# A change to a kernel

A Trainium2 kernel in raw Bass. Each change is traced through the code before it is run; then its result is given, and at the end why.

## The kernel

This version passes the check below. Parts that the changes do not touch are left out, as marked.

~~~python
import concourse.bass as bass
from concourse import mybir
from contextlib import ExitStack
import math
def gnn_kernel(nc, x, src, dst, etype, ew, bases, w_comp, h_bias, W1, b1, out):
    f32, bf16, f16 = mybir.dt.float32, mybir.dt.bfloat16, mybir.dt.float16
    i32, u32, u16 = mybir.dt.int32, mybir.dt.uint32, mybir.dt.uint16
    ALU = mybir.AluOpType
    ACT = mybir.ActivationFunctionType
    AX = mybir.AxisListType
    P = 128
    N, D = x.shape
    E = src.shape[0]
    R, NB = w_comp.shape
    FT = D // P
    NT = -(-N // P)
    XROWS = [min(P, N - P * i) for i in range(NT)]
    EP, EC = 125, E // 125
    assert EP * EC == E
    ECUT = [(0, 112), (112, EP)]
    PAD_DST = float(1 << 20)
    EPS = 1e-5
    HUP = 2.0 ** 11
    ZDOWN = 2.0 ** -27
    FAC = 4096.0
    TN = 64
    HA = NT // 2
    NTI = 2 * NT
    PORDER = [5, 4, 6, 9, 3, 7, 2, 8, 1, 0]
    PAIR = [(2 * p, NTI - 1 - 2 * p) for p in range(NT)]
    PAIR_OF = [t // 2 if t % 2 == 0 else (NTI - 1 - t) // 2 for t in range(NTI)]
    TORDER = [t for p in PORDER for t in sorted(PAIR[p])]
    TROWS = [min(TN, N - TN * t) for t in range(NTI)]
    ROWS = [TN + TROWS[b] for a, b in PAIR]
    assert all(TROWS[a] == TN for a, b in PAIR)
    COL = [0] * NT
    for n, i in enumerate(sorted(range(NT), key=lambda i: -ROWS[i])):
        COL[i] = P * n
    def tile_col(t):
        return COL[PAIR_OF[t]] + TN * (t % 2)
    def halves(i):
        return [(TN * t, TROWS[t], TN * (t % 2)) for t in PAIR[i]]
    def share(i):
        lo, hi = (math.sqrt(min(TN * k, N) / N) for k in (i, i + 1))
        return hi - lo
    SLOTS = [-(-int(E * share(i) + 2.0 * math.sqrt(E * share(i) * (1 - share(i)))) // P) for i in TORDER]
    WIN = [min(TN, 3 + math.ceil(1.2 * P * 2 * math.sqrt(N * min(TN * (i + 1), N)) / E)) for i in TORDER]
    S0 = [sum(SLOTS[:r]) for r in range(NTI)]
    SL = sum(SLOTS)
    LAST = [S0[r] + SLOTS[r] - 1 for r in range(NTI)]
    TILE_AT = [r for r in range(NTI) for _ in range(SLOTS[r])]
    C0 = -(-SL // P)
    SLP = C0 * P
    REP = 14
    WMAX = max(WIN)
    UN = 8
    ROW = 2 * D + P
    BQ = 4
    BATCHES = [(s, min(BQ, S0[r] + SLOTS[r] - s), r) for r in range(NTI) for s in range(S0[r], S0[r] + SLOTS[r], BQ)]
    BATCH_AT = [n for n, (s, k, r) in enumerate(BATCHES) for _ in range(k)]
    SRING = 3
    WPACK, WBITS, WLOAD = 4, 6, 6
    assert TN <= 1 << WBITS
    VB = 8
    VN = SLP // VB
    NVAL = -(-SL // VB)
    VEARLY = 3
    SLV = NVAL * VB
    rec_d = nc.dram_tensor("edge_records", [E + P, 4], f32, kind="Internal").ap()
    tab0_d = nc.dram_tensor("rows_layer0", [N, ROW], f16, kind="Internal").ap()
    xbase_d = nc.dram_tensor("x_base", [N, D], f32, kind="Internal").ap()
    x1_d = nc.dram_tensor("x_layer1", [N, D], f32, kind="Internal").ap()
    cext_d = nc.dram_tensor("counts_any_order", [2, P, NT * N], f16, kind="Internal").ap()
    ctx = ExitStack()
    with ctx:
        def sb(name, shape, dt):
            return ctx.enter_context(nc.sbuf_tensor(name, shape, dt))
        def sem(name):
            return ctx.enter_context(nc.semaphore(name))
# ... lines 80 to 87 left out
        oh_r = gath_flat.bitcast(bf16).rearrange("p (k d) -> p k d", k=UN)[:, :, 2 * D:ROW]
        room_c = sb("room_c", [P, NT * N // 2], f32)
        C = room_c[:, :].bitcast(f16).rearrange("p (a d) -> p a d", a=NT)
# ... lines 91 to 108 left out
        oh_ad = sb("oh_ad", [P, SRING, BQ, HA * WMAX], bf16)
# ... lines 110 to 116 left out
        ones = sb("ones", [P, P], f32)
# ... lines 118 to 130 left out
        SQ_EW, SQ_WC, SQ_W, SQ_B, SQ_BASE, NSQ = 0, 1, 2, 3, 4, 4 + NB
# ... lines 132 to 135 left out
        SC_V, SC_W, SC_U, SC_BASE, NSC = range(5)
# ... lines 137 to 142 left out
        def carve(words, at=0):
            state = [at]
            def take(dt, n):
                a = state[0]
                state[0] += n if dt in (f32, i32, u32) else -(-n // 2)
                assert state[0] <= words.shape[1], (state[0], words.shape)
                return words[:, a:state[0]].bitcast(dt)
            return take
# ... lines 151 to 153 left out
        TZ = 5
# ... lines 155 to 181 left out
        squares = val[:, :, :].rearrange("p t b -> p (t b)")
        junk = squares[:, SLV * NB - FT * D // 2:].bitcast(bf16)
        take_v = carve(squares[:, 0:SLV * NB - FT * D // 2], VEARLY * VB * NB)
        side_f, tile_f = take_v(f32, SLV), take_v(f32, SLV)
        tile_s = take_v(u32, SLV)
        take_g = carve(gath_flat.bitcast(f32))
        viol = take_g(f32, EC)[0:EP, :]
        rec_w = take_g(f32, EC * 4)
        rec = rec_w[0:EP, :].rearrange("p (c k) -> p c k", k=4)
        row_f, same, pack_f = rec_w[0:1, 0:SLP], rec_w[0:1, SLP:2 * SLP], rec_w[0:1, 2 * SLP:2 * SLP + SLP // WPACK]
        take_g = carve(gath_flat.bitcast(f32), 5 * ROW // 2)
        win_c, valid, dloc_f, code_f = (take_g(f32, SLV) for _ in range(4))
        have, ok3 = take_g(f32, 1), take_g(f32, 3)
        ok = take_g(f32, 1)
        PS = ctx.enter_context(nc.psum_tensor("PS", [P, 8, D], f32))
        CB, PB, MB, IB = 4, 5, 6, 7
        iota_n = PS[:, IB, 0:P]
        def table_of(i):
            return table_z[0:XROWS[i], i, :, :] if i < TZ else table_c[0:XROWS[i], i - TZ, :, :]
        def zbank(f):
            return PS[:, f, :].rearrange("p (b n) -> p b n", n=TN)
        NV = 20
        STEPS = [[] for _ in range(SL + NV)]
        PROD = [[] for _ in range(SL + NV)]
        NM = 3 * NB * FT
        SQ_SETUP, SC_AT, BS_AT, WT_AT = 3, 11, 15, 38
        for r in range(NTI):
            STEPS[LAST[r]].append(("flush", r))
            STEPS[LAST[r] + (3 if r + 1 < NTI else 1)].append(("own", r))
        for n in range(NB):
            STEPS[BS_AT + 5 * n // 2].append(("bsplit", n))
# ... lines 213 to 215 left out
        STEPS[SC_AT].append(("largest", 0))
        STEPS[SC_AT + 2].append(("scale", 0))
        for f in range(FT):
            STEPS[WT_AT + f].append(("wt", f))
        for v in range(VEARLY, NVAL):
            STEPS[VB * v - 22].append(("types", v))
            STEPS[VB * v - 19].append(("look", v))
        STEPS[SL + 1].append(("deg", 0))
        def place_products():
            GATHER, LAND, FREE, READY, RESERVE, FIRST = 5.8, 12.0, 26.0, 15.0, 26, 34
            def edge_units(s):
                return 12 * (NB * WIN[TILE_AT[s]] / D + 0.02) + 0.4
            t_pe = t_g = 0.0
            t_done, t_free, t_ready, t_last = [], 0.0, {}, 0.0
            extra = [0.0] * (SL + NV)
            q = m = 0
            ends = {}
            for s in range(SL):
                r = TILE_AT[s]
                t_g = max(t_g, t_done[s - UN] + 2.0 if s >= UN else 0.0) + GATHER
                t_pe = max(t_pe, t_g + LAND, t_free if s == S0[r] else 0.0) + edge_units(s)
                t_done.append(t_pe)
                if s == LAST[r]:
                    t_free = t_pe + FREE
                    if r % 2:
                        t_ready[r // 2] = t_pe + READY
                t_pe += extra[s]
                if s + 1 == SL:
# ... lines 244 to 299 left out
        VEND = max(s for s, ss in enumerate(STEPS) if ss or PROD[s]) + 1
        SHARED = []
# ... lines 302 to 322 left out
        s_xbase = sem("s_xbase")
        s_ohlt = sem("s_ohlt")
        s_cntmm = sem("s_cntmm")
        s_offs = sem("s_offs")
        s_padr = sem("s_padr")
        s_loc = sem("s_loc")
        s_slotmm = sem("s_slotmm")
        s_tr = sem("s_tr")
        s_have = sem("s_have")
        s_okmm = sem("s_okmm")
        s_flag = sem("s_flag")
        s_srcs = sem("s_srcs")
        s_cols = sem("s_cols")
        s_sq0 = sem("s_sq0")
        s_zero_sq = sem("s_zero_sq")
        s_sqt = [sem("s_sqt0"), sem("s_sqt1")]
        s_sqd = [sem("s_sqd0"), sem("s_sqd1")]
        s_sqall = [sem("s_sqall0"), sem("s_sqall1")]
        s_sqread = sem("s_sqread")
# ... lines 342 to 353 left out
        s_valf = sem("s_valf")
        s_valhi = sem("s_valhi")
        s_val = sem("s_val")
        s_gathered = [sem(f"s_gathered{k}") for k in range(UN)]
        s_used = sem("s_used")
        s_mask = sem("s_mask")
        s_sel = sem("s_sel")
        s_hi = sem("s_hi")
        s_lo = sem("s_lo")
        s_zero = sem("s_zero")
        s_ci = sem("s_ci")
        s_cand = sem("s_cand")
        s_cst = sem("s_cst")
        s_own = sem("s_own")
        s_degp = sem("s_degp")
        s_deg = sem("s_deg")
        s_prod = sem("s_prod")
        s_sqb = sem("s_sqb")
        s_bhi = sem("s_bhi")
# ... lines 373 to 418 left out
        s_any_zero = sem("s_any_zero")
        block = ctx.enter_context(nc.Block())
        def shared_free(eng, use):
            n = SHARED.index(use)
            kind, k = SHARED[n - 1] if n else ("first", 0)
            if kind == "types":
                eng.wait_ge(s_oht, k + 1)
            elif kind == "look":
                eng.wait_ge(s_valf, k + 1)
            elif kind == "turn":
                eng.wait_ge(s_hlo, k + 1)
            elif kind == "proj":
                eng.wait_ge(s_ub, k + 1)
            elif kind == "wt":
                eng.wait_ge(s_wlo, k + 1)
            elif kind == "largest":
                eng.wait_ge(s_sqd[1], 1)
            else:
                eng.wait_ge(s_sqread, 1 if kind == "first" else 2)
        UHOME = {PORDER[q]: (zt_words[0][:, D * q:D * (q + 1)] if q < 8 else
                             gath_flat[:, 2 * D * (q - 8):2 * D * (q - 7)].bitcast(f32)) for q in range(NT)}
        def u_part(i, s):
            return UHOME[i].bitcast(f16)[:, D * s:D * (s + 1)]
        def out_tmp(i):
            return room_b[:, D * (i % 8):D * (i % 8 + 1)]
# ... lines 444 to 464 left out
        def final(i):
            return u_t[:, i, :] if i != PORDER[-1] else x1_t[:, (NT - 1) % 2, :]
        FBANK = [(0, 1, 2, 3, 4, 5, 6, 7)[j % 8] for j in range(NT)]
        BEGUN = 5
# ... lines 469 to 476 left out
            def load_base(n):
                sp.dma_start(base_in[:, n + 2, :, :], bases[n, :, :].rearrange("(f p) o -> p f o", p=P)).then_inc(s_bin[n], 16)
# ... lines 479 to 513 left out
            def load_x(q):
                for d, n, p in halves(PORDER[q]):
                    sp.dma_start(x1_t[p:p + n, q % 2, :], xbase_d[d:d + n, :]).then_inc(s_xb[q % 2], 16)
# ... lines 517 to 545 left out
        def _(pool):
# ... lines 547 to 551 left out
            g.memset(past[:, 1:2], PAD_DST).then_inc(s_rec, 1)
            for r, i in enumerate(TORDER):
                before = TORDER[r - 1] if r else None
                g.memset(start_v[:, r:r + 1], float(S0[r]))
                g.memset(d_base[:, r:r + 1], float(TN * i - (TN * before if r else 0)))
                g.memset(d_win[:, r:r + 1], float(WIN[r] - (WIN[r - 1] if r else 0)))
            for r in range(NTI):
                last = g.memset(win_c[:, S0[r]:S0[r] + SLOTS[r] if r + 1 < NTI else SLV], float(WIN[r]))
            last.then_inc(s_iota, 1)
            pool.wait_ge(s_rec_out, 48)
            pool.wait_ge(s_offs, 1)
            for c in range(C0):
                pool.indirect_dma_start(
                    out=padr[:, c, :, :].rearrange("p e k -> p (e k)"), out_offset=None, in_=rec_d[:, :],
                    in_offset=bass.IndirectOffsetOnAxis(ap=offs[:, c:c + 1], axis=0)).then_inc(s_padr, 16)
            pool.wait_ge(s_tab0, 16 * (NT + 3))
            pool.wait_ge(s_flag, 1)
            any_order = pool.value_load(flag[0:1, 0:1], min_val=0, max_val=1)
            with pool.If(any_order > 0):
                with pool.Fori(0, EC) as j:
                    pool.wait_ge(s_any_v, j * 8 + 5)
                    pool.nop(nofuse=True)
                    pool.indirect_dma_start(
                        out=gath[0:EP, 0, :], out_offset=None, in_=tab0_d[:, :],
# ... lines 576 to 581 left out
            def gather(s):
                if s >= UN:
                    pool.wait_ge(s_used, s - UN + 1)
                pool.indirect_dma_start(
                    out=gath[:, s % UN, :], out_offset=None, in_=tab0_d[:, :],
                    in_offset=bass.IndirectOffsetOnAxis(ap=srcs[:, s:s + 1], axis=0)).then_inc(s_gathered[s % UN], 16)
            pool.wait_ge(s_srcs, 1)
            for s in range(SL):
# ... lines 590 to 593 left out
        def _(act):
# ... lines 595 to 613 left out
            for lo, hi in ECUT:
                act.dma_start(rec_d[0:E, :].rearrange("(p c) k -> p (c k)", p=EP)[lo:hi, :], rec_w[lo:hi, :]).then_inc(s_rec_out, 16)
            act.dma_start(rec_d[E:E + P, :], past).then_inc(s_rec_out, 16)
            act.wait_ge(s_zero_sq, 1)
# ... lines 618 to 622 left out
            def high(i):
                act.wait_ge(s_h0, i + 1)
                a.copy(table_of(i)[:, 0, :], x_in[0:XROWS[i], i, :]).then_inc(s_h0hi, 1)
# ... lines 626 to 632 left out
            def val_hi(v):
                act.wait_ge(s_valf, v + 1)
                a.copy(val_parts[:, VB * v:VB * (v + 1), :, 1], val_f[:, v % 2, :, :]).then_inc(s_valhi, 1)
            def clear(bank, done):
                a.copy(PS[:, bank, :], zeros[:, 0:1].to_broadcast([P, D])).then_inc(done, 1)
            def squares_of(n):
                if n < NB:
                    act.wait_ge(s_bin[n], 16)
                    t, k = base_in[:, n + 2, :, :].rearrange("p f o -> p (f o)"), SQ_BASE + n
                else:
                    act.wait_ge(s_win, 16)
                    t, k = w_in.rearrange("p c i -> p (c i)"), SQ_W
                if n:
                    act.wait_ge(s_sqb, n)
                a.activation(junk, t, ACT.Square, accum_out=sq[:, k:k + 1]).then_inc(s_sqb, 1)
            for v in range(VEARLY):
                val_hi(v)
            act.wait_ge(s_sqt[0], 1)
            for n in range(SQ_SETUP):
                squares_of(n)
            act.wait_ge(s_flag, 1)
            for bank in range(FT + 1):
                clear(bank, s_zero)
            any_order = act.value_load(flag[0:1, 0:1], min_val=0, max_val=1)
            with act.If(any_order > 0):
                with act.Fori(0, EC) as j:
                    for h in range(2):
                        act.wait_ge(s_any_z, j * 2 + (h + 1))
                        act.nop(nofuse=True)
                        for f in range(FT):
                            a.copy(any_zt[:, f, :, TN * h:TN * (h + 1)], zbank(f)).then_inc(s_any_zc, 1)
                    act.wait_ge(s_any_p, j + 1)
                    act.nop(nofuse=True)
                    a.copy(any_msg, PS[0:EP, PB, :]).then_inc(s_any_msg, 1)
                act.wait_ge(s_any_xi, 1)
                for bank in range(FT):
                    clear(bank, s_any_zero)
                act.wait_ge(s_any_out, 96 * NT)
            act.wait_ge(s_tab0, 16 * (NT + 3))
            act.dma_start(w_in, W1.rearrange("(c p) i -> p c i", p=P)).then_inc(s_win, 16)
            def flush(r):
                i, q, h = TORDER[r], r // 2, TORDER[r] % 2
                n, at = TROWS[i], tile_col(i)
                if r % 2 == 0 and q >= 2:
                    act.wait_ge(s_prod, q - 1)
                if r == 2:
                    act.wait_ge(s_blo, NB)
                act.wait_ge(s_used, LAST[r] + 1)
                for f in range(FT):
                    a.activation(zt[q % 2][:, 0, f, :, TN * h:TN * (h + 1)], zbank(f), ACT.Copy, scale=ZDOWN).then_inc(s_hi, 1)
                for f in range(FT):
                    act.wait_ge(s_lo, FT * r + f + 1)
                    clear(f, s_zero)
                act.wait_ge(s_ci, r + 1)
                clear(CB, s_zero)
                act.wait_ge(s_cand, r + 1)
                for k in range(2):
                    a.copy(C[:, HA * k:HA * (k + 1), at:at + n],
                           c_i[:, k, :].rearrange("p (a d) -> p a d", d=TN)[:, :, 0:n]).then_inc(s_cst, 1)
            def split_base(n):
                if n == 0:
                    act.wait_ge(s_scaled, 1)
                if n >= 2:
                    act.wait_ge(s_blo, n - 1)
                a.activation(base_hl[:, n, 0, :, :], base_in[:, n + 2, :, :], ACT.Copy,
                             scale=scale[:, SC_BASE:SC_BASE + 1]).then_inc(s_bhi, 1)
            def split_w(f):
                act.wait_ge(s_wtr, f + 1)
                a.activation(w1t[:, 0, f, :], PS[:, MB, :], ACT.Copy, scale=scale[:, SC_W:SC_W + 1]).then_inc(s_whi, 1)
            def normalise(q):
                r = ROWS[PORDER[q]]
                act.wait_ge(s_stat1, q + 1)
                a.activation(rstd[0:r, q:q + 1], mv[0:r, q, 1:2], ACT.Sqrt, bias=eps_t[0:r, :]).then_inc(s_sd1, 1)
                act.wait_ge(s_nmr1, q + 1)
                if q:
                    act.wait_ge(s_htr, q)
                a.activation(h_t[0:r, :], x1_t[0:r, q % 2, :], ACT.Relu, bias=nmr[0:r, q:q + 1],
                             scale=rstd[0:r, q:q + 1]).then_inc(s_h1, 1)
            def turned(q):
                r = ROWS[PORDER[q]]
                act.wait_ge(s_htr, q + 1)
                if q:
                    act.wait_ge(s_u, q)
                a.copy(hT_t[:, 0, :, 0:r], PS[:, MB, :].rearrange("p (f n) -> p f n", f=FT)[:, :, 0:r]).then_inc(s_hhi, 1)
            def scaled_u(q):
                i = PORDER[q]
                r = ROWS[i]
                if q == 0:
                    act.wait_ge(s_dis, 1)
                    act.wait_ge(s_prod, NT - 1)
                act.wait_ge(s_ub, q + 1)
                a.activation(u_part(i, 0)[0:r, :], u_t[0:r, i, :], ACT.Copy, scale=dis_up[0:r, i:i + 1]).then_inc(s_uhi, 1)
# ... lines 725 to 754 left out
        def _(dve):
            v = nc.vector
            chain = [0]
            def link(ins):
                ins.then_inc(s_link, 1)
                chain[0] += 1
                dve.wait_ge(s_link, chain[0])
# ... lines 762 to 771 left out
            link(v.tensor_copy(part_f[:, :], part_i))
            v.tensor_scalar(ident[:, :], iota_f[:, :], part_f[:, :], None, ALU.is_equal).then_inc(s_ident, 1)
            for s in range(2):
                for h in range(2):
                    there = slice(TN * h, TN * (h + 1))
                    v.tensor_scalar(ident_fac[there, s, :], iota_f[there, :], part_f[there, :], 1.0 if s == h else FAC,
                                    ALU.is_equal, ALU.mult).then_inc(s_ident_fac, 1)
            v.tensor_scalar(iota_n, iota_f[:, :], 1.0, None, ALU.add)
            dve.wait_ge(s_edst, 32)
            link(v.tensor_scalar(t_i, e_dst, TN.bit_length() - 1, None, ALU.logical_shift_right))
            link(v.tensor_copy(ga, t_i))
            for r, i in enumerate(TORDER):
                v.tensor_scalar(oh_lt[:, r, :], ga, float(i), None, ALU.is_lt).then_inc(s_ohlt, 1)
            dve.wait_ge(s_iota, 4)
            for c in range(C0):
# ... lines 787 to 794 left out
            def moments0(i):
                r = XROWS[i]
                dve.wait_ge(s_xin[i], 16)
                link(v.bn_stats(stats[0:r, :], x_in[0:r, i, :]))
                link(v.bn_aggr(mv[0:r, i, :], stats[0:r, :]))
# ... lines 800 to 816 left out
            dve.wait_ge(s_wc, 64)
            v.tensor_reduce(sq[:, SQ_WC:SQ_WC + 1], wc, AX.X, ALU.max, apply_absolute_value=True).then_inc(s_sq0, 1)
            dve.wait_ge(s_sd0, 1)
            link(v.reciprocal(rstd[:, :], rstd[:, :]))
# ... lines 821 to 830 left out
            for c in range(C0):
                v.tensor_scalar(padr[:, c, :, 1], padr[:, c, :, 1], bw_f[:, c:c + 1], None, ALU.subtract).then_inc(s_loc, 1)
            for c in range(C0):
                v.tensor_copy(typ16[:, c, :], padr[:, c, :, 2]).then_inc(s_loc, 1)
            def low(i):
                dve.wait_ge(s_h0hi, i + 1)
                t = table_of(i)
                v.tensor_tensor(t[:, 1, :], x_in[0:XROWS[i], i, :], t[:, 0, :], ALU.subtract).then_inc(s_h0lo, 1)
            def columns_max(n):
                dve.wait_ge(s_sqt[n], 1)
                link(v.tensor_reduce(sq_max[0:NSQ, :], PS[0:NSQ, MB, 0:P], AX.X, ALU.max))
                v.tensor_scalar(sq_diag[0:NSQ, :], ident[0:NSQ, 0:NSQ], sq_max[0:NSQ, :], None, ALU.mult).then_inc(s_sqd[n], 1)
            def columns_read(n):
                dve.wait_ge(s_sqall[n], 1)
                v.tensor_copy(sq_all[:, :], PS[:, MB, 0:NSQ]).then_inc(s_sqread, 1)
                dve.wait_ge(s_sqread, n + 1)
# ... lines 847 to 854 left out
            for s in range(3):
                part = wparts[:, s, :].rearrange("p (t b) -> p t b", b=NB)
                if s < 2:
                    link(v.tensor_copy(part, wblk))
                    link(v.tensor_tensor(wblk, wblk, part, ALU.subtract))
                else:
                    v.tensor_copy(part, wblk).then_inc(s_wparts, 1)
            dve.wait_ge(s_slotmm, 1)
            begins = PS[0:1, CB, 0:SLP].rearrange("p (g k) -> p g k", k=WPACK)
            link(v.tensor_copy(pack_f, begins[:, :, WPACK - 1]))
            for k in reversed(range(WPACK - 1)):
                there = pack_f if k else slots[0:1, :]
                link(v.scalar_tensor_tensor(there, pack_f, float(1 << WBITS), begins[:, :, k], ALU.mult, ALU.add))
            link(v.tensor_copy(row_f, PS[0:1, PB, 0:SLP]))
            low(0)
            v.tensor_tensor(same[:, 0:SL - REP], row_f[:, REP:SL], row_f[:, 0:SL - REP], ALU.is_equal)
            dve.wait_ge(s_tr, 1)
            link(v.tensor_copy(dloc_f, PS[:, 1, 0:SLV]))
            v.reduce_sum(same[:, SL:SL + 1], same[:, 0:SL - REP], AX.X)
            link(v.tensor_tensor(valid, dloc_f, win_c, ALU.is_lt))
            link(v.reduce_sum(have, valid[:, 0:SL], AX.X))
            v.tensor_scalar(have, have, -float(E) / P, None, ALU.add).then_inc(s_have, 1)
            dve.wait_ge(s_tr, 2)
            v.tensor_copy(srcs[:, :], PS[:, 2, 0:SLV]).then_inc(s_srcs, 1)
            def powers(lo, hi):
                bd, he, sc, us = (t[:, lo:hi] for t in (bound, half_e, scale_i, unscale_i))
                link(v.tensor_scalar(bd, bd, 1e-36, 1e36, ALU.max, ALU.min))
                link(v.tensor_scalar(he, bd.bitcast(i32), 23, None, ALU.logical_shift_right))
                link(v.tensor_scalar(he, he, 3.0, None, ALU.add))
                link(v.tensor_scalar(he, he, 1, None, ALU.logical_shift_right))
                v.tensor_scalar(sc, he, -1.0, 127.0 + 79.0, ALU.mult, ALU.add)
                link(v.tensor_scalar(us, he, 127.0 - 79.0, None, ALU.add))
                v.tensor_scalar(sc, sc, 23, None, ALU.logical_shift_left)
                link(v.tensor_scalar(us, us, 23, None, ALU.logical_shift_left))
            HH = 1.001 * D
# ... lines 890 to 893 left out
            link(v.tensor_tensor(bound[:, SC_V:SC_V + 1], sq_max[:, :], sq_max[:, :], ALU.mult))
            dve.wait_ge(s_okmm, 1)
            link(v.tensor_scalar(ok3, PS[:, 0, 0:3], 0.0, None, ALU.is_equal))
            link(v.tensor_reduce(ok, ok3, AX.X, ALU.min))
# ... lines 898 to 900 left out
            def one_hot_types(k):
                dve.wait_ge(s_types, k + 1)
                if k >= 2:
                    dve.wait_ge(s_look, k - 1)
                v.tensor_scalar(oh_t[:, k % 2, :, :].rearrange("p j e -> p (j e)"), PS[:, MB, 0:VB // 4 * P], rel[:, :], None,
                                ALU.is_equal).then_inc(s_oht, 1)
            def values_full(k):
                dve.wait_ge(s_look, k + 1)
                if k >= 2:
                    dve.wait_ge(s_val, k - 1)
                v.tensor_tensor(val_f[:, k % 2, :, :], PS[:, MB, 0:VB * NB].rearrange("p (t b) -> p t b", b=NB),
                                wtT[:, VB * k:VB * (k + 1)].unsqueeze(2).to_broadcast([P, VB, NB]),
                                ALU.mult).then_inc(s_valf, 1)
            def values_low(k):
                hi, lo = (val_parts[:, VB * k:VB * (k + 1), :, s] for s in (1, 0))
                dve.wait_ge(s_valhi, k + 1)
                v.tensor_tensor(lo, val_f[:, k % 2, :, :], hi, ALU.subtract).then_inc(s_val, 1)
            low(1)
            one_hot_types(0)
# ... lines 920 to 947 left out
            def select(n):
# ... lines 949 to 957 left out
                v.tensor_tensor(mask, iota_n[:, 0:w].unsqueeze(1).to_broadcast([P, k, w]),
                                dloc[:, s:s + k].unsqueeze(2).to_broadcast([P, k, w]), ALU.is_equal).then_inc(s_mask, 1)
                v.tensor_tensor(oh_ad[:, there, 0:k, 0:HA * w],
                                iota_n[:, 0:HA * w].unsqueeze(1).to_broadcast([P, k, HA * w]),
# ... lines 962 to 974 left out
            with dve.If(any_order > 0):
# ... lines 976 to 982 left out
                with dve.Fori(0, EC) as j:
                    def column(t):
                        return t[:, bass.ds(j, 1)]
# ... lines 986 to 994 left out
                    for i in range(NT):
                        for h, t in enumerate(PAIR[i]):
                            there, k = slice(TN * h, TN * (h + 1)), COL[i] // P
                            v.tensor_scalar(any_s[:, i, there], iota_f[0:EP, 0:TN], float(TN * t), any_srcf, ALU.add, ALU.is_equal)
                            last = v.tensor_scalar(any_d[:, k, there], iota_f[0:EP, 0:TN], float(TN * t), any_dstf, ALU.add,
                                                   ALU.is_equal)
                    last.then_inc(s_any_v, 1)
                    dve.wait_ge(s_any_v, j * 8 + 8)
                    for h in range(2):
                        if h:
                            dve.wait_ge(s_any_z, j * 2 + 1)
                        v.scalar_tensor_tensor(
                            any_sel, iota_n[0:EP, 0:TN].unsqueeze(1).to_broadcast([EP, NB, TN]), any_own[0:EP, h:h + 1],
                            any_val.unsqueeze(2).to_broadcast([EP, NB, TN]), ALU.is_equal, ALU.mult).then_inc(s_any_sel, 1)
                    for i in range(NT):
                        r = ROWS[i]
# ... lines 1011 to 1017 left out
                    dve.wait_ge(s_any_ca, j * NT + NT)
                v.reduce_sum(any_deg, any_c, AX.X).then_inc(s_any_xi, 1)
                dve.wait_ge(s_any_xi, 1)
                v.tensor_copy(deg[:, :], any_deg)
# ... lines 1022 to 1025 left out
                for i in range(NT):
# ... lines 1027 to 1030 left out
                    dve.wait_ge(s_any_fin, NT + 2 * i + 1)
                    v.tensor_tensor(any_stage, any_c[:, i, :], any_stage, ALU.subtract).then_inc(s_any_fin, 1)
                dve.wait_ge(s_any_out, 96 * NT)
            def flush(r):
                i, q, h = TORDER[r], r // 2, TORDER[r] % 2
                for f in range(FT):
                    hi, lo = (zt[q % 2][:, s, f, :, TN * h:TN * (h + 1)] for s in range(2))
                    dve.wait_ge(s_hi, FT * r + f + 1)
                    v.scalar_tensor_tensor(lo, zbank(f), ZDOWN, hi, ALU.mult, ALU.subtract).then_inc(s_lo, 1)
                if r:
                    dve.wait_ge(s_cst, 2 * r)
                v.tensor_copy(c_i[:, 0, :], PS[:, CB, 0:HA * TN]).then_inc(s_ci, 1)
                dve.wait_ge(s_ci, r + 1)
                v.tensor_scalar(c_i[:, 1, :], c_i[:, 0, :], int(FAC).bit_length() - 1, None, ALU.logical_shift_right)
                v.tensor_scalar(c_i[:, 0, :], c_i[:, 0, :], int(FAC) - 1, None, ALU.bitwise_and).then_inc(s_cand, 1)
            def own(r):
# ... lines 1047 to 1053 left out
                if r:
                    dve.wait_ge(s_deg, r)
                v.reduce_sum(deg_p[:, :], C[:, :, col:col + n], AX.X).then_inc(s_degp, 1)
                dve.wait_ge(s_degp, r + 1)
                v.tensor_tensor(deg[:, :], deg[:, :], deg_p[:, :], ALU.add).then_inc(s_deg, 1)
            def scales():
                columns_read(1)
                link(v.tensor_reduce(bound[:, SC_BASE:SC_BASE + 1], sq_all[:, SQ_BASE:SQ_BASE + NB], AX.X, ALU.max))
                v.tensor_copy(bound[:, SC_W:SC_W + 1], sq_all[:, SQ_W:SQ_W + 1])
                link(v.scalar_tensor_tensor(bound[:, SC_U:SC_U + 1], sq_all[:, SQ_W:SQ_W + 1], HH, sq_all[:, SQ_B:SQ_B + 1],
                                            ALU.mult, ALU.add))
                link(v.tensor_scalar(bound[:, SC_U:SC_U + 1], bound[:, SC_U:SC_U + 1], 2.0, None, ALU.mult))
                powers(SC_W, NSC)
                v.tensor_scalar(unscale_x[:, :], unscale[:, SC_V:SC_V + 1], unscale[:, SC_BASE:SC_BASE + 1],
                                1.0 / (HUP * ZDOWN), ALU.mult, ALU.mult).then_inc(s_scaled, 1)
                dve.wait_ge(s_scaled, 1)
            def split_base(n):
                dve.wait_ge(s_bhi, n + 1)
                v.scalar_tensor_tensor(base_hl[:, n, 1, :, :], base_in[:, n + 2, :, :], scale[:, SC_BASE:SC_BASE + 1],
                                       base_hl[:, n, 0, :, :], ALU.mult, ALU.subtract).then_inc(s_blo, 1)
            def split_w(f):
                dve.wait_ge(s_whi, f + 1)
                v.scalar_tensor_tensor(w1t[:, 1, f, :], PS[:, MB, :], scale[:, SC_W:SC_W + 1], w1t[:, 0, f, :],
                                       ALU.mult, ALU.subtract).then_inc(s_wlo, 1)
            def layer1(q):
                r = ROWS[PORDER[q]]
# ... lines 1080 to 1096 left out
            def turned(q):
                r = ROWS[PORDER[q]]
                hi, lo = (hT_t[:, s, :, 0:r] for s in range(2))
                dve.wait_ge(s_hhi, q + 1)
                v.tensor_tensor(lo, PS[:, MB, :].rearrange("p (f n) -> p f n", f=FT)[:, :, 0:r], hi,
                                ALU.subtract).then_inc(s_hlo, 1)
            def add_b(q):
                i = PORDER[q]
                r = ROWS[i]
                dve.wait_ge(s_u, q + 1)
                v.scalar_tensor_tensor(u_t[0:r, i, :], PS[0:r, MB, :], unscale[0:r, SC_W:SC_W + 1], b1_t[0:r, :],
                                       ALU.mult, ALU.add).then_inc(s_ub, 1)
            def degrees():
                dve.wait_ge(s_deg, NTI)
                v.tensor_scalar(deg[:, :], deg[:, :], 1.0, None, ALU.max).then_inc(s_degsum, 1)
                dve.wait_ge(s_sqrt, 1)
                link(v.reciprocal(deg[:, :], deg_p[:, :]))
                v.tensor_scalar(dis_up[:, :], deg[:, :], scale[:, SC_U:SC_U + 1], None, ALU.mult)
                v.tensor_scalar(deg_p[:, :], deg[:, :], unscale[:, SC_U:SC_U + 1], None, ALU.mult).then_inc(s_dis, 1)
                dve.wait_ge(s_dis, 1)
            def scaled_u(q):
                i = PORDER[q]
                r = ROWS[i]
                dve.wait_ge(s_uhi, q + 1)
                v.scalar_tensor_tensor(u_part(i, 1)[0:r, :], u_t[0:r, i, :], dis_up[0:r, i:i + 1], u_part(i, 0)[0:r, :],
                                       ALU.mult, ALU.subtract).then_inc(s_uev, 1)
            for s in range(VEND):
                while (sent < len(BATCHES) and BATCHES[sent][0] <= s + 8
# ... lines 1125 to 1167 left out
        def _(pe):
            mm, tr = nc.tensor.matmul, nc.tensor.transpose
            pe.wait_ge(s_ohlt, NTI)
            pe.wait_ge(s_ident, 1)
            for j in range(EC // 20):
                last = mm(PS[:, 0, 0:NTI * 20], ones_b[0:EP, :], oh_lt[:, :, 20 * j:20 * (j + 1)], start=(j == 0),
                          stop=(j == EC // 20 - 1))
            last.then_inc(s_cntmm, 1)
            def columns_of(n):
                tr(PS[0:NSQ, MB, 0:P], sq[:, :], ident[:, :]).then_inc(s_sqt[n], 1)
            def largest(n):
                pe.wait_ge(s_sqd[n], 1)
                mm(PS[:, MB, 0:NSQ], ones[0:NSQ, :], sq_diag[0:NSQ, :], start=True, stop=True).then_inc(s_sqall[n], 1)
            pe.wait_ge(s_sq0, 2)
            columns_of(0)
            pe.wait_ge(s_loc, 2 * C0)
            for c in range(C0):
                mm(PS[0:1, CB, P * c:P * (c + 1)], w_f[:, c:c + 1], ident[:, :], start=True, stop=True)
                last = mm(PS[0:1, PB, P * c:P * (c + 1)], low_f[:, c:c + 1], ident[:, :], start=True, stop=True)
            last.then_inc(s_slotmm, 1)
            for bank, field in ((1, 1), (2, 0), (3, 3)):
                for c in range(C0):
                    last = tr(PS[:, bank, P * c:P * (c + 1)], padr[:, c, :, field], ident[:, :])
                last.then_inc(s_tr, 1)
            largest(0)
            pe.wait_ge(s_have, 1)
            mm(PS[:, 0, 0:1], ones[:, :], have, start=True, stop=True)
            mm(PS[:, 0, 1:2], ones[0:EP, :], viol_s, start=True, stop=True)
            mm(PS[:, 0, 2:3], ones[0:1, :], same[:, SL:SL + 1], start=True, stop=True).then_inc(s_okmm, 1)
            def types(k):
                shared_free(pe, ("types", k))
                for j in range(VB // 4):
                    for t in range(4):
                        s = VB * k + 4 * j + t
                        last = mm(PS[R * t:R * (t + 1), MB, P * j:P * (j + 1)], ident_b[:, s % P:s % P + 1].to_broadcast([P, R]),
                                  typ16[:, s // P, :], start=True, stop=True)
                last.then_inc(s_types, 1)
            def look(k):
                shared_free(pe, ("look", k))
                for j in range(VB // 4):
                    for s in range(3):
                        last = mm(PS[:, MB, 4 * NB * j:4 * NB * (j + 1)], oh_t[:, k % 2, j, :], wparts[:, s, :],
                                  start=(s == 0), stop=(s == 2))
                last.then_inc(s_look, 1)
            pe.wait_ge(s_wparts, 1)
            for k in range(VEARLY):
                types(k)
                look(k)
            pe.wait_ge(s_flag, 1)
            any_order = pe.value_load(flag[0:1, 0:1], min_val=0, max_val=1)
            with pe.If(any_order > 0):
                pe.wait_ge(s_zero, FT + 1)
                for n in range(NB):
                    pe.wait_ge(s_bin[n], 16)
                with pe.Fori(0, EC) as j:
                    for h in range(2):
                        pe.wait_ge(s_any_sel, j * 2 + (h + 1))
                        pe.nop(nofuse=True)
                        if h:
                            pe.wait_ge(s_any_zc, j * (2 * FT) + FT)
                            pe.nop(nofuse=True)
                        for f in range(FT):
                            last = mm(PS[:, f, :], any_h[:, P * f:P * (f + 1)], any_sel.rearrange("p b n -> p (b n)"),
                                      start=True, stop=True)
                        last.then_inc(s_any_z, 1)
                    pe.wait_ge(s_any_zc, j * (2 * FT) + 2 * FT)
                    pe.nop(nofuse=True)
                    for b in range(NB):
                        for f in range(FT):
                            last = mm(PS[0:EP, PB, :], any_zt[:, f, b, 0:EP], base_in[:, b + 2, f, :],
                                      start=(b == f == 0), stop=(b == NB - 1 and f == FT - 1))
                    last.then_inc(s_any_p, 1)
                    pe.wait_ge(s_any_msg, j + 1)
                    pe.nop(nofuse=True)
                    for i in range(NT):
                        if i:
                            pe.wait_ge(s_any_xa, j * NT + i)
                            pe.nop(nofuse=True)
                        mm(PS[0:ROWS[i], MB, :], any_d[:, COL[i] // P, 0:ROWS[i]], any_msg, start=True, stop=True).then_inc(s_any_x, 1)
                    for i in range(NT):
                        if i:
                            pe.wait_ge(s_any_ca, j * NT + i)
                            pe.nop(nofuse=True)
                        for k in range(3):
                            n = min(D, N - D * k)
                            last = mm(PS[:, k, 0:n], any_s[:, i, :], any_d.rearrange("p a d -> p (a d)")[:, D * k:D * k + n],
                                      start=True, stop=True)
                        last.then_inc(s_any_c, 1)
                    pe.wait_ge(s_any_xa, j * NT + NT)
                    pe.nop(nofuse=True)
                    pe.wait_ge(s_any_ca, j * NT + NT)
                    pe.nop(nofuse=True)
                pe.wait_ge(s_any_zero, FT)
            window = {}
            def slot_windows(s):
                lo = s // WPACK
                k = min(WLOAD, LAST[TILE_AT[s]] // WPACK + 1 - lo)
                words = nc.values_load_multi_w_load_instructions(
                    slots[0:1, lo:lo + k], engines=bass.OrderedEngineSet([pe.engine]), min_val=0,
                    max_val=(1 << WPACK * WBITS) - 1, skip_runtime_bounds_check_because="a word of WPACK begins")[1]
                for n in range(WPACK * lo, min(WPACK * (lo + k), SL)):
                    begin = words[n // WPACK - lo] // (1 << WBITS * (n % WPACK)) % (1 << WBITS)
                    window[n] = begin.with_bounds(min_val=0, max_val=TN - WIN[TILE_AT[n]])
            def edges(s, at):
                r = TILE_AT[s]
                n, w = BATCH_AT[s], WIN[r]
                here, k = n % SRING, s - BATCHES[n][0]
                pe.wait_ge(s_gathered[s % UN], 16 * (s // UN + 1))
                if k == 0:
                    pe.wait_ge(s_sel, n + 1)
                if s == S0[r]:
                    pe.wait_ge(s_zero, (FT + 1) * (r + 1))
                for f in range(FT):
                    there = zbank(f)[:, :, bass.ds(at, w)]
                    for t, u in ((0, 1), (0, 0), (1, 1)):
                        mm(there, gath[:, s % UN, D * t + P * f:D * t + P * (f + 1)], sel_parts[:, here, k, 0:NB * w, u],
                           start=False, stop=True, skip_group_check=True)
                there = PS[:, CB, 0:HA * TN].rearrange("p (a n) -> p a n", n=TN)[:, :, bass.ds(at, w)]
                mm(there, oh_r[:, s % UN, :], oh_ad[:, here, k, 0:HA * w], start=False, stop=True,
                   skip_group_check=True).then_inc(s_used, 1)
            def product(q, lo, hi):
                r = ROWS[PORDER[q]]
                if lo == 0:
                    pe.wait_ge(s_lo, FT * (2 * q + 2))
                    if q == 0:
                        pe.wait_ge(s_blo, NB)
                    else:
                        pe.wait_ge(s_x1, q)
                for m in range(lo, hi):
                    b, f, k = m // (3 * FT), m // 3 % FT, m % 3
                    t, u = ((0, 0), (0, 1), (1, 0))[k]
                    last = mm(PS[0:r, PB, :], zt[q % 2][:, t, f, b, 0:r], base_hl[:, b, u, f, :], start=(m == 0), stop=(m == NM - 1))
                if hi == NM:
                    last.then_inc(s_prod, 1)
            def turn(q):
                r = ROWS[PORDER[q]]
                shared_free(pe, ("turn", q))
                pe.wait_ge(s_h1, q + 1)
                for f in range(FT):
                    last = tr(PS[:, MB, P * f:P * f + r], h_t[0:r, P * f:P * (f + 1)], ident[0:r, 0:r])
                last.then_inc(s_htr, 1)
            def project(q):
                r = ROWS[PORDER[q]]
                shared_free(pe, ("proj", q))
                pe.wait_ge(s_hlo, q + 1)
                if q == 0:
                    pe.wait_ge(s_wlo, FT)
                for f in range(FT):
                    for s, t in ((0, 0), (0, 1), (1, 0)):
                        last = mm(PS[0:r, MB, :], hT_t[:, s, f, 0:r], w1t[:, t, f, :],
                                  start=(f == s == t == 0), stop=(f == FT - 1 and s == 1))
                last.then_inc(s_u, 1)
            def turn_w(f):
                shared_free(pe, ("wt", f))
                for c in range(FT):
                    last = tr(PS[:, MB, P * c:P * (c + 1)], w_in[:, c, P * f:P * (f + 1)], ident[:, :])
                last.then_inc(s_wtr, 1)
            slot_windows(0)
            for s in range(VEND):
# ... lines 1327 to 1349 left out
            def gcn(j, qs):
# ... lines 1351 to 1359 left out
                def one(q, t, lhs):
                    i = PORDER[q]
                    first = q == t == 0 and lhs is C
                    there = C[0:ROWS[i], i, COL[j]:COL[j] + r] if lhs is C else cext[0:ROWS[i], lhs, i, COL[j]:COL[j] + r]
                    return mm(PS[0:r, FBANK[j], :], there, u_part(i, t)[0:ROWS[i], :], start=first, stop=True,
                              skip_group_check=not first)
                for q in qs:
                    if j == 0 or q == NT - 1:
# ... lines 1368 to 1370 left out
                            one(q, t, C)
                with pe.If(any_order > 0):
                    pe.wait_ge(s_cext, 32)
                    for q in qs:
                        for t in range(2):
                            for k in range(2):
                                one(q, t, k)
                if qs[-1] == NT - 1:
                    one(NT - 1, 1, C).then_inc(s_fin, 1)
            pe.wait_ge(s_zero, (FT + 1) * (NTI + 1))
            pe.wait_ge(s_own, NTI)
            early = list(range(NT - 1))
            begun = 0
            for step in (turn, project, None):
                if step is not None:
                    step(NT - 1)
                for _ in range(2 if step is not None else 1):
                    if begun < BEGUN:
                        gcn(begun, early)
                        begun += 1
            for j in range(NT):
                gcn(j, [NT - 1] if j < begun else list(range(NT)))
_INS = ['x', 'src', 'dst', 'edge_type_32', 'edge_weight1', 'L0_gnn_bases', 'L0_gnn_w_comp', 'L0_gnn_h_bias',
        'L1_gnn_W', 'L1_gnn_b']
def kernel(**inputs):
# ... lines 1396 to 1401 left out
    for name in _INS:
        a = _np.ascontiguousarray(inputs[name])
        arrays[f"in_{name}_dram"] = a
        args.append(nc.dram_tensor(f"in_{name}_dram", a.shape, _mybir.dt.from_np(a.dtype), kind="ExternalInput").ap())
    shape = inputs["x"].shape
    args.append(nc.dram_tensor("out_0_dram", shape, _mybir.dt.float32, kind="ExternalOutput").ap())
# ... lines 1408 to 1411 left out
~~~

## The check

Each version is built for the chip and then run in the instruction-level simulator with its race detector on. The run must end, and the outputs must be finite and agree with the reference within bounds. A version can fail by a data race, a semaphore race, a deadlock, NaN or inf, wrong values, a read of memory that it has not written, or a refusal by the build. The simulator fills memory that was never written with NaN and refuses most reads of bytes that still belong to an earlier tile. The race detector takes semaphore waits and drains, with what follows from them, as order. Queue order serves between TensorE's matmuls and transposes, except in the row-tile case below; on another engine it does not order a compute instruction's write after an earlier compute instruction's read, whatever the distance. It also counts as data races, when nothing orders them, two engines on one PSUM bank and 32-partition quadrant, reads included; two matmuls from different row tiles of one tiling mode into one bank and quadrant; and two Pool instructions in which different Q7 cores both read or both write the same 16 partitions, the cores being counted from each operand's start partition. A wait on an engine's compute instruction covers its earlier compute instructions. Most reads of SBUF or PSUM bytes last written under another tensor's name are refused, padding included.

## Change 1, to the kernel above

~~~diff
--- before.py
+++ after.py
@@ -188,11 +188,17 @@
         viol = take_g(f32, EC)[0:EP, :]
         rec_w = take_g(f32, EC * 4)
         rec = rec_w[0:EP, :].rearrange("p (c k) -> p c k", k=4)
-        row_f, same, pack_f = rec_w[0:1, 0:SLP], rec_w[0:1, SLP:2 * SLP], rec_w[0:1, 2 * SLP:2 * SLP + SLP // WPACK]
+        NSAME = SL - REP
+        row_f, same, pack_f = rec_w[0:1, 0:SLP], rec_w[0:1, SLP:3 * SLP], rec_w[0:1, 3 * SLP:3 * SLP + SLP // WPACK]
+        hops = same[:, NSAME:NSAME + SL + 1]
+        bad = same[:, 2 * SLP - 1:]
+        assert NSAME + SL + 1 < 2 * SLP
         take_g = carve(gath_flat.bitcast(f32), 5 * ROW // 2)
         win_c, valid, dloc_f, code_f = (take_g(f32, SLV) for _ in range(4))
         have, ok3 = take_g(f32, 1), take_g(f32, 3)
         ok = take_g(f32, 1)
+        gap_max = take_g(f32, SL + 1)[0:1, :]
+        assert all(TROWS[i] == TN for i in TORDER[:-1])
         PS = ctx.enter_context(nc.psum_tensor("PS", [P, 8, D], f32))
         CB, PB, MB, IB = 4, 5, 6, 7
         iota_n = PS[:, IB, 0:P]
@@ -222,7 +228,7 @@
             STEPS[VB * v - 19].append(("look", v))
         STEPS[SL + 1].append(("deg", 0))
         def place_products():
-            GATHER, LAND, FREE, READY, RESERVE, FIRST = 5.8, 12.0, 26.0, 15.0, 26, 34
+            GATHER, LAND, FREE, READY, RESERVE, FIRST = 5.8, 12.0, 14.0, 15.0, 14, 34
             def edge_units(s):
                 return 12 * (NB * WIN[TILE_AT[s]] / D + 0.02) + 0.4
             t_pe = t_g = 0.0
@@ -329,6 +335,7 @@
         s_slotmm = sem("s_slotmm")
         s_tr = sem("s_tr")
         s_have = sem("s_have")
+        s_gap = sem("s_gap")
         s_okmm = sem("s_okmm")
         s_flag = sem("s_flag")
         s_srcs = sem("s_srcs")
@@ -360,7 +367,6 @@
         s_sel = sem("s_sel")
         s_hi = sem("s_hi")
         s_lo = sem("s_lo")
-        s_zero = sem("s_zero")
         s_ci = sem("s_ci")
         s_cand = sem("s_cand")
         s_cst = sem("s_cst")
@@ -558,6 +564,11 @@
             for r in range(NTI):
                 last = g.memset(win_c[:, S0[r]:S0[r] + SLOTS[r] if r + 1 < NTI else SLV], float(WIN[r]))
             last.then_inc(s_iota, 1)
+            for r in range(NTI):
+                g.memset(gap_max[:, S0[r]:LAST[r] + 1], float(WIN[r]))
+            for r in range(NTI):
+                g.memset(gap_max[:, LAST[r]:LAST[r] + 1], float(WIN[r] - TN if r + 1 < NTI else TN - TROWS[TORDER[r]]))
+            g.memset(gap_max[:, SL:SL + 1], 0.0).then_inc(s_gap, 1)
             pool.wait_ge(s_rec_out, 48)
             pool.wait_ge(s_offs, 1)
             for c in range(C0):
@@ -651,8 +662,6 @@
             for n in range(SQ_SETUP):
                 squares_of(n)
             act.wait_ge(s_flag, 1)
-            for bank in range(FT + 1):
-                clear(bank, s_zero)
             any_order = act.value_load(flag[0:1, 0:1], min_val=0, max_val=1)
             with act.If(any_order > 0):
                 with act.Fori(0, EC) as j:
@@ -665,7 +674,7 @@
                     act.nop(nofuse=True)
                     a.copy(any_msg, PS[0:EP, PB, :]).then_inc(s_any_msg, 1)
                 act.wait_ge(s_any_xi, 1)
-                for bank in range(FT):
+                for bank in range(FT + 1):
                     clear(bank, s_any_zero)
                 act.wait_ge(s_any_out, 96 * NT)
             act.wait_ge(s_tab0, 16 * (NT + 3))
@@ -680,11 +689,6 @@
                 act.wait_ge(s_used, LAST[r] + 1)
                 for f in range(FT):
                     a.activation(zt[q % 2][:, 0, f, :, TN * h:TN * (h + 1)], zbank(f), ACT.Copy, scale=ZDOWN).then_inc(s_hi, 1)
-                for f in range(FT):
-                    act.wait_ge(s_lo, FT * r + f + 1)
-                    clear(f, s_zero)
-                act.wait_ge(s_ci, r + 1)
-                clear(CB, s_zero)
                 act.wait_ge(s_cand, r + 1)
                 for k in range(2):
                     a.copy(C[:, HA * k:HA * (k + 1), at:at + n],
@@ -867,15 +871,20 @@
                 link(v.scalar_tensor_tensor(there, pack_f, float(1 << WBITS), begins[:, :, k], ALU.mult, ALU.add))
             link(v.tensor_copy(row_f, PS[0:1, PB, 0:SLP]))
             low(0)
-            v.tensor_tensor(same[:, 0:SL - REP], row_f[:, REP:SL], row_f[:, 0:SL - REP], ALU.is_equal)
+            v.tensor_tensor(same[:, 0:NSAME], row_f[:, REP:SL], row_f[:, 0:NSAME], ALU.is_equal)
             dve.wait_ge(s_tr, 1)
             link(v.tensor_copy(dloc_f, PS[:, 1, 0:SLV]))
-            v.reduce_sum(same[:, SL:SL + 1], same[:, 0:SL - REP], AX.X)
             link(v.tensor_tensor(valid, dloc_f, win_c, ALU.is_lt))
             link(v.reduce_sum(have, valid[:, 0:SL], AX.X))
             v.tensor_scalar(have, have, -float(E) / P, None, ALU.add).then_inc(s_have, 1)
             dve.wait_ge(s_tr, 2)
             v.tensor_copy(srcs[:, :], PS[:, 2, 0:SLV]).then_inc(s_srcs, 1)
+            begin = PS[0:1, CB, 0:SL + 1]
+            v.tensor_tensor(hops[:, 0:SL], begin[:, 1:SL + 1], begin[:, 0:SL], ALU.subtract)
+            link(v.tensor_copy(hops[:, SL:SL + 1], begin[:, 0:1]))
+            dve.wait_ge(s_gap, 1)
+            link(v.tensor_tensor(hops, hops, gap_max, ALU.is_gt))
+            v.reduce_sum(bad, same[:, 0:NSAME + SL + 1], AX.X).then_inc(s_have, 1)
             def powers(lo, hi):
                 bd, he, sc, us = (t[:, lo:hi] for t in (bound, half_e, scale_i, unscale_i))
                 link(v.tensor_scalar(bd, bd, 1e-36, 1e36, ALU.max, ALU.min))
@@ -1190,10 +1199,10 @@
                     last = tr(PS[:, bank, P * c:P * (c + 1)], padr[:, c, :, field], ident[:, :])
                 last.then_inc(s_tr, 1)
             largest(0)
-            pe.wait_ge(s_have, 1)
+            pe.wait_ge(s_have, 2)
             mm(PS[:, 0, 0:1], ones[:, :], have, start=True, stop=True)
             mm(PS[:, 0, 1:2], ones[0:EP, :], viol_s, start=True, stop=True)
-            mm(PS[:, 0, 2:3], ones[0:1, :], same[:, SL:SL + 1], start=True, stop=True).then_inc(s_okmm, 1)
+            mm(PS[:, 0, 2:3], ones[0:1, :], bad, start=True, stop=True).then_inc(s_okmm, 1)
             def types(k):
                 shared_free(pe, ("types", k))
                 for j in range(VB // 4):
@@ -1216,7 +1225,6 @@
             pe.wait_ge(s_flag, 1)
             any_order = pe.value_load(flag[0:1, 0:1], min_val=0, max_val=1)
             with pe.If(any_order > 0):
-                pe.wait_ge(s_zero, FT + 1)
                 for n in range(NB):
                     pe.wait_ge(s_bin[n], 16)
                 with pe.Fori(0, EC) as j:
@@ -1257,7 +1265,7 @@
                     pe.nop(nofuse=True)
                     pe.wait_ge(s_any_ca, j * NT + NT)
                     pe.nop(nofuse=True)
-                pe.wait_ge(s_any_zero, FT)
+                pe.wait_ge(s_any_zero, FT + 1)
             window = {}
             def slot_windows(s):
                 lo = s // WPACK
@@ -1275,15 +1283,18 @@
                 pe.wait_ge(s_gathered[s % UN], 16 * (s // UN + 1))
                 if k == 0:
                     pe.wait_ge(s_sel, n + 1)
-                if s == S0[r]:
-                    pe.wait_ge(s_zero, (FT + 1) * (r + 1))
+                first = s == S0[r]
                 for f in range(FT):
                     there = zbank(f)[:, :, bass.ds(at, w)]
+                    if first and r:
+                        pe.wait_ge(s_lo, FT * (r - 1) + f + 1)
                     for t, u in ((0, 1), (0, 0), (1, 1)):
                         mm(there, gath[:, s % UN, D * t + P * f:D * t + P * (f + 1)], sel_parts[:, here, k, 0:NB * w, u],
-                           start=False, stop=True, skip_group_check=True)
+                           start=first and t == 0 and u == 1, stop=True, skip_group_check=True)
                 there = PS[:, CB, 0:HA * TN].rearrange("p (a n) -> p a n", n=TN)[:, :, bass.ds(at, w)]
-                mm(there, oh_r[:, s % UN, :], oh_ad[:, here, k, 0:HA * w], start=False, stop=True,
+                if first and r:
+                    pe.wait_ge(s_ci, r)
+                mm(there, oh_r[:, s % UN, :], oh_ad[:, here, k, 0:HA * w], start=first, stop=True,
                    skip_group_check=True).then_inc(s_used, 1)
             def product(q, lo, hi):
                 r = ROWS[PORDER[q]]
@@ -1377,7 +1388,8 @@
                                 one(q, t, k)
                 if qs[-1] == NT - 1:
                     one(NT - 1, 1, C).then_inc(s_fin, 1)
-            pe.wait_ge(s_zero, (FT + 1) * (NTI + 1))
+            pe.wait_ge(s_lo, FT * NTI)
+            pe.wait_ge(s_ci, NTI)
             pe.wait_ge(s_own, NTI)
             early = list(range(NT - 1))
             begun = 0
~~~

### Trace

**Step 1. Hunks in order.**
- Carve: `same` grows from SLP to 2·SLP columns of `rec_w`, and `pack_f` moves to 3·SLP. New views are `hops` and `bad`. `gap_max` (SL+1 words) comes from `gath_flat`.
- `place_products`: FREE goes 26→14 and RESERVE 26→14.
- Semaphores: `s_gap` is added, `s_zero` removed.
- Pool: memsets into `gap_max`, the last one incrementing `s_gap`.
- ACT: the initial clears of banks 0..4 go, the any-order branch clears FT+1 banks, and `flush` loses its clears and two kinds of wait.
- DVE: the old `reduce_sum` into `same[:, SL]` goes. A subtraction of two views of bank CB, a copy, a comparison and a sum into `bad` are added, and `s_have` gets a second increment.
- PE: `s_have` waits for 2, and the matmul reads `bad`. Two `s_zero` waits go, and `s_any_zero` waits for FT+1.
- PE `edges`: start flags replace the clears, with waits on `s_lo` and `s_ci`. The last wait before `gcn` becomes `s_lo`, `s_ci`.

**Step 2. Sizes.** `PS[:, 0, 0:NTI * 20]` with NTI = 20 needs 400 columns, so D = 512, FT = 4, and NB = 8 because `zbank` splits 512 by 64. The `take_v` carve asserts 192 + 3·SLV ≤ 8·SLV − 1024, so SLV ≥ 244. N and E are not printed. With N = 1250 and E = 30000, EC = 240 and the slots add up to about 254, so SLP = 256; then 3·256 + 64 = 832 ≤ 960 words of `rec_w`. With E = 40000, EC = 320, SL is about 336 and SLP = 384; 1152 + 96 = 1248 ≤ 1280. `gath_flat` has 8·576 = 4608 words and the carve starts at 2880, leaving 1728. At SL = 336 it takes 1344 + 5 + 337 = 1686. Both fit at these plausible sizes. The exact size cannot be formed from the page.

**Step 3. `bad` and `hops`.** `same` has 2·SLP columns, so `same[:, 2 * SLP - 1:]` is one column. `hops` starts at NSAME = SL − 14 and ends at 2·SL − 13, below 2·SLP by the assert. The final sum reads `same[:, 0:NSAME+SL+1]`. The first part comes from `is_equal`, and the rest from the subtraction and copy. Every byte is written, and links separate the dependent pairs.

**Step 4. Does the coverage test mean what the start flags need?** `start=True` clears bits over the bank but writes only the window, so columns that no window covers keep the last tile's data. Within a tile, a hop above WIN is flagged. At the last slot of every tile but the last in `TORDER` the bound is WIN − TN. Begins are bounded by 0 and TN − WIN, so there only next = 0 with last = TN − WIN passes. `hops[:, SL]` against 0.0 forces the first begin to be 0. The idea is sound. The value of begin at slot SL comes from left-out lines.

**Step 5. Operands of the subtraction.** The new lines are
`begin = PS[0:1, CB, 0:SL + 1]`
`v.tensor_tensor(hops[:, 0:SL], begin[:, 1:SL + 1], begin[:, 0:SL], ALU.subtract)`.
Both tensor inputs lie in PSUM, bank 4, partition 0, and the engine is VectorE. The Trainium skill's PSUM page allows a VectorE instruction at most one tensor input from PSUM; on the chip the second is read as zeros, with no error. Is either a pointer scalar, or part of an exempt pair? No: each has SL elements and the instruction is a plain `tensor_tensor`. Do the printed neighbours do likewise? `scalar_tensor_tensor(there, pack_f, ..., begins[:, :, k], ...)` pairs SBUF with PSUM, and `mask` pairs `iota_n` in PSUM with `dloc`. `values_full` pairs PS with `wtT`. None clearly takes two from PSUM. This operand pair breaks a hardware rule, and a builder that checks operands refuses it.

**Step 6. If it were accepted.** With the second input as zeros, hop s would be begin[s+1]. At LAST[0] the value is 0 against WIN − 64, which is negative, so `is_gt` gives 1. Then `bad` > 0, and the flag would send every input down the any-order branch. If instead both inputs are read properly, the test behaves as in step 4.

**Step 7. `gap_max` memsets.** The first loop writes S0..LAST. The second writes column LAST again, with no wait between them on Pool. Is write after write ordered there? Both start at partition 0, so the Q7 core is the same. `squares_of` does wait on `s_sqb` before rewriting `junk`, though, which suggests such pairs are guarded elsewhere. The stated rules do not settle it, so it stays a possible B. DVE's read waits for `s_gap` 1. The gathers that later overwrite these bytes follow `s_flag`, and the `okmm` chain needs `s_have` 2.

**Step 8. PE against the readers of banks 0..4.** For r = 1, f = 0 PE waits `s_lo` ≥ 1; for r = 10, f = 2, ≥ 39; for r = 19, f = 3, ≥ 76. DVE waits `s_hi` ≥ FT·r+f+1 before its read, so ACT's read of that bank is covered too. For CB the wait is `s_ci` ≥ r, incremented by the copy out of CB. For r = 0 PE has passed `s_flag`, the same signal that used to release the clears. In order (0,1),(0,0),(1,1), start falls on the first product only, and each f has its own bank. The final 80 on `s_lo` and 20 on `s_ci` cover every flush.

**Step 9. Removed waits in ACT `flush`.** The `s_lo` and `s_ci` waits went with the clears. `act.wait_ge(s_cand, r + 1)` remains, and DVE issues the `lo` writes and the `c_i` copy before that increment. `zt` reuse keeps its `s_prod` wait. In the any-order branch five clears meet `s_any_zero` ≥ 5. No cycle appears: DVE's flush never waits for the next tile.

**Step 10. Weighing.** Step 5 is met when the kernel is built and holds for every schedule and input. Step 7 is only possible and comes later. The rest of the start-flag rewrite holds on the printed lines. The forecast is a refusal by the build over the `tensor_tensor` with two PSUM inputs. The remaining doubt is whether this builder and simulator enforce that rule.

Verdict before the run: the build refuses it (chance of passing: 17 in 100).

### Result

The version was refused by the build.

~~~text
AssertionError: tensor_tensor: in0 and in1 cannot both be in PSUM; an instruction reads at most one non-scalar input from PSUM (copy one to SBUF first)
  line 1420, in kernel: gnn_kernel(nc, *args)
  line 758, in gnn_kernel: @block.vector
  line 883, in _: v.tensor_tensor(hops[:, 0:SL], begin[:, 1:SL + 1], begin[:, 0:SL], ALU.subtract)
~~~

## Trying a fix

Step 5 found this fault: line 883 is the `hops` subtraction, whose in0 and in1, `begin[:, 1:SL + 1]` and `begin[:, 0:SL]`, both lie in PSUM bank CB. A repair can put one of them in SBUF first; `hops[:, 0:SL]` already has the right size.

~~~diff
--- before.py
+++ after.py
@@ -881,5 +881,6 @@
             v.tensor_copy(srcs[:, :], PS[:, 2, 0:SLV]).then_inc(s_srcs, 1)
             begin = PS[0:1, CB, 0:SL + 1]
-            v.tensor_tensor(hops[:, 0:SL], begin[:, 1:SL + 1], begin[:, 0:SL], ALU.subtract)
+            link(v.tensor_copy(hops[:, 0:SL], begin[:, 0:SL]))
+            v.tensor_tensor(hops[:, 0:SL], begin[:, 1:SL + 1], hops[:, 0:SL], ALU.subtract)
             link(v.tensor_copy(hops[:, SL:SL + 1], begin[:, 0:1]))
             dve.wait_ge(s_gap, 1)
~~~

The subtraction now has one PSUM and one SBUF input. `link` completes the copy before `hops` is read, and the output matches in1 exactly, so the in-place write is elementwise. No space or semaphore is added; `chain` counts the extra increment. Remaining risks were hidden by the build stop: the unwaited second memset of each `LAST` column of `gap_max`, the left-out source of the begin at SL, and the start flags. They look smaller than the chance of a pass. Chance of passing: 77 in 100.

The patched version failed with a data race.

~~~text
RaceCondition: Single-core race (core 0)
WRITE(gath) without proper synchronization with prior op WRITE(gath) which is Pool instruction #90, but this WRITE is only synchronized with Pool instructions through #8.
Prior Instruction I-474 :  PL Memset out=[dt.float32@gath_set+4229:[[4608, 1], [1, 13]]] mode=Const constant=1092616192 
Current Instruction I-494 :  PL Memset out=[dt.float32@gath_set+4241:[[4608, 1], [1, 1]]] mode=Const constant=3260547072 
~~~

### A second try, on top of the first

The first fault is gone: the build passed, and the run now shows one that it hid, the overlap left open in step 7. I-474 fills 13 columns of `gath` from word 4229 with 10.0, the bits 1092616192: tile 0 of `gap_max`, where WIN[0] is 10. I-494 writes word 4241, the last of those 13, with -54.0, which is `WIN[r] - TN`. Both are Pool memsets, and Pool is synchronized only through its instruction #8, while the prior write is #90. The change's second loop over `LAST[r]` set it off, for every tile. The second loop must follow the completion of the first. One increment on the last memset of the first loop and one wait do that, also for a tile of one slot, where shortening the first fill would leave an empty range. DVE must then wait for 2.

~~~diff
--- before.py
+++ after.py
@@ -566,5 +566,7 @@
             last.then_inc(s_iota, 1)
             for r in range(NTI):
-                g.memset(gap_max[:, S0[r]:LAST[r] + 1], float(WIN[r]))
+                last = g.memset(gap_max[:, S0[r]:LAST[r] + 1], float(WIN[r]))
+            last.then_inc(s_gap, 1)
+            pool.wait_ge(s_gap, 1)
             for r in range(NTI):
                 g.memset(gap_max[:, LAST[r]:LAST[r] + 1], float(WIN[r] - TN if r + 1 < NTI else TN - TROWS[TORDER[r]]))
@@ -884,5 +886,5 @@
             v.tensor_tensor(hops[:, 0:SL], begin[:, 1:SL + 1], hops[:, 0:SL], ALU.subtract)
             link(v.tensor_copy(hops[:, SL:SL + 1], begin[:, 0:1]))
-            dve.wait_ge(s_gap, 1)
+            dve.wait_ge(s_gap, 2)
             link(v.tensor_tensor(hops, hops, gap_max, ALU.is_gt))
             v.reduce_sum(bad, same[:, 0:NSAME + SL + 1], AX.X).then_inc(s_have, 1)
~~~

The wait covers the whole first loop, so all 20 overlapping writes become ordered. `s_gap` reaches 2 only on the memset of column SL, which follows the second loop, so DVE's wait for 2 covers every column; the first increment precedes Pool's own wait, so no cycle arises. No space is added. Later code has still not been shown to run: the start flags and the begin at SL carry the remaining risk. Chance of passing: 84 in 100.

The patched version passed the check.

The run confirms both mends: one PSUM input in the subtraction, and ordered memsets. The patched version was not run on a chip. The patch cures the fault for the check and keeps the whole change; a wait now separates the two Pool loops. "tile 0 of `gap_max`" is rank r = 0; `TORDER[0]` is tile 9. Ending the first fill at `LAST[r]` would need no Pool wait and no fill where `SLOTS[r]` is 1.

## Why change 1 failed

The deciding rule is the builder's: an instruction reads at most one non-scalar input from PSUM. The Trainium skill's PSUM page gives the same limit for VectorE. Before change 1, the printed reads of the begins in bank CB took one PSUM view per instruction.

The second fault has its own rule. Of two Pool memsets that write the same bytes, the second needs a wait or a drain that covers the first; the check does not take Pool's queue order in its place. Before the change `gap_max` did not exist, and the `win_c` fills write disjoint columns, so no such pair arose there.

On a chip. The build refuses this version, so no program exists and nothing reaches a chip.

The trace in hindsight. The forecast was right; step 5 decided it by placing both inputs in bank CB. Step 2 rested on assumed N and E, and step 4 left the begin at slot SL to lines not printed. The refusal settles the doubt in step 10 whether the builder enforces the limit. Step 7's doubt about the doubly written last columns is settled by the first try's run: the race detector refuses the pair, and the patched version puts a wait between the two loops. Step 6's all-zero reading is not run.

To carry over. When a change adds a two-input VectorE instruction, resolve each view to its memory: two shifted views of one PSUM tensor still count as two PSUM tensor inputs, and one must come from SBUF. When it adds two Pool fills of the same columns, look for a wait or a drain between them.
